# A change to a kernel

A Trainium2 kernel in raw Bass. Each change is traced through the code before it is run; then its result is given, and at the end why.

## The inputs

The reference program's inputs, by name, type and shape:

~~~text
x: float32 [16, 64, 512]
ctx_4096: float32 [16, 64, 512]
pos_BxS2: int32 [16, 64]
mask_BxSxS2_ik0: int32 [16, 64, 64]
mask_1x1xSxS2_ff0: float32 [1, 1, 64, 64]
g_xattn: float32 [2]
g_ffn: float32 [2]
L0_xattn_Wq: float32 [512, 4096]
L0_xattn_Wk: float32 [512, 1024]
L0_xattn_Wv: float32 [512, 1024]
L0_xattn_Wo: float32 [4096, 512]
L0_ffn_gate_w: float32 [16, 512]
L0_ffn_u: float32 [896, 512]
L0_ffn_g: float32 [896, 512]
L0_ffn_d: float32 [512, 896]
L1_xattn_Wq: float32 [4096, 512]
L1_xattn_Wk: float32 [1024, 512]
L1_xattn_Wv: float32 [1024, 512]
L1_xattn_Wo: float32 [512, 4096]
L1_xattn_q_norm_w: float32 [128]
L1_xattn_k_norm_w: float32 [128]
L1_ffn_A: float32 [4, 16, 512]
L1_ffn_B: float32 [4, 512, 16]
L1_ffn_Wr: float32 [4, 512]
~~~

## The kernel

This version passes the check below. Parts that the changes do not touch are left out, as marked.

~~~python
from contextlib import ExitStack
import concourse.bass as bass
import numpy as np
from concourse import mybir
P = 128
B, S, E = 16, 64, 512
T = B * S
NT = T // P
KC = E // P
H, G, D = 32, 8, 128
J = H // G
GB = 4
NB = G // GB
BW = GB * D
HALF = T // 2
PAIRS = NT // 2
JS = J * S
QT = HALF // 2
WD = 2 * D
W0 = 3
SC = PAIRS * JS
QB = 32
NQ = SC // QB
# ... lines 24 to 29 left out
RG = NX + FI
LX, LR, LO = 4, 16, 512
LM = LX * LR
LN = LM + LX
# ... lines 34 to 40 left out
FR = mybir.dt.float32r
# ... lines 42 to 50 left out
def build(nc, x, ctx_t, pos, mask0, mask1, gate_in, wq0, wq1, wk0, wk1, wv0, wv1, wo0, wo1, up_t, rglu_t, down_t,
# ... lines 52 to 54 left out
    class Stage:
        def __init__(self, name, again=None, earlier=None):
            self.name, self.made, self.earlier = name, again.made if again else {}, earlier or {}
        def __getitem__(self, what):
            if what not in self.made:
                self.made[what] = stack.enter_context(nc.semaphore(f"{self.name}_{what}"))
# ... lines 61 to 63 left out
    def alloc(where, *buffers):
        return [where.enter_context(nc.sbuf_tensor(n, shape, dt)) for n, shape, dt in buffers]
    with stack:
        ps_q = [stack.enter_context(nc.psum_tensor(f"ps_q{i}", [P, 512], F32)) for i in range(2)]
        ps_s = stack.enter_context(nc.psum_tensor("ps_s", [P, SC], F32))
# ... lines 69 to 73 left out
        hT_hi, hT_lo = alloc(stack, ("hT_hi", [P, KC, T], FR), ("hT_lo", [P, KC, T], FR))
        with ExitStack() as a:
            wo_last_b1, = alloc(a, ("wo_last_b1", [P, 2, E], FR))
# ... lines 77 to 83 stand in the diff
            ("zero_b", [P, 1], F32))
        with ExitStack() as a:
# ... lines 86 to 91 left out
        mask_i, = alloc(stack, ("mask_i", [P, 2, PAIRS, 2, QB], I32))
        mask1_sb, qk_in, qk_w, _ = alloc(stack, ("mask1_sb", [P, 2, QB], F32), ("qk_in", [P, 2], F32), ("qk_w", [P, 1], F32),
# ... lines 94 to 106 left out
        with ExitStack() as a:
            _, l_lg, l_top, l_rep, l_ex, l_sum, l_rec, l_m, mT = alloc(
# ... lines 109 to 129 left out
        with ExitStack() as a:
            _, wo_last_a = alloc(a, ("pad_glu", [P, KC, RG], F32), ("wo_last_a", [P, 2, E], FR))
        with ExitStack() as a:
            _, sg, gu, hid = alloc(
                a, ("pad_gated", [P, 4, KC, P], F32), ("sg", [P, 2, FH], F32), ("gu", [P, 2, FH], F32),
                ("hid", [P, FI], F32))
        with ExitStack() as a:
            a_raw, b_raw, a_mean, gate_l = alloc(
                a, ("a_raw", [P, KC, LN], F32), ("b_raw", [P, LO], F32), ("a_mean", [P, LN], F32), ("gate_l", [P, 1], F32))
        with ExitStack() as a:
            _, t2_lo, t3_hi, t3_lo, s2_lo = alloc(
# ... lines 141 to 148 stand in the diff
            u_raw, = alloc(a, ("u_raw", [P, KC, FI], F32))
        with ExitStack() as here:
# ... lines 151 to 159 left out
            r_t, r_s, r_q = alloc(here, ("r_t", [P, SC // 2], F32), ("r_s", [P, NQ], F32), ("r_q", [P, NQ], F32))
# ... lines 161 to 163 left out
            kT, qT = alloc(here, ("kT", [P, 2, HALF], F32), ("qT", [P, 2, J, HALF], F32))
            with ExitStack() as a:
                q_t1, q_t2 = alloc(a, ("q_t1", [P, 2, HALF], F32), ("q_t2", [P, 2, HALF], F32))
            q_sq, _ = alloc(here, ("q_sq", [P, J, HALF], F32), ("pad_router", [P, 64], F32))
            mx_a, mx_c, sm_a, sm_c, p_rec = alloc(
# ... lines 169 to 175 stand in the diff
            dT_hi, dT_lo, _, uT_hi, uT_lo, hdT_hi, hdT_lo = alloc(
                here, ("dT_hi", [P, FT, E], FR), ("dT_lo", [P, FT, E], FR), ("pad_up", [P, T], F32), ("uT_hi", [P, KC, FI], FR),
# ... lines 178 to 194 left out
        ln_signals = {"sd": 2, "rs": 2} | dict.fromkeys(("stats", "moments", "normed", "transposed", "hi", "lo"), NT)
        att = [Stage("att")]
        att.append(Stage("att", att[0], att_signals))
        lns = [Stage("ln")]
# ... lines 199 to 220 left out
        def ln_sd(act, c, h, parts=HALVES):
            act.wait_ge(*c("moments", parts[h][1]))
            own = slice(*parts[h])
            nc.scalar.activation(ln_sd_sb[:, own], ln_mv[:, own, 1], ACT.Sqrt, bias=eps_ln[:, 0:1]).then_inc(c["sd"], 1)
        def ln_rs(dve, c, h, parts=HALVES):
            dve.wait_ge(*c("sd", h + 1))
            own = slice(*parts[h])
            nc.vector.reciprocal(ln_rs_sb[:, own], ln_sd_sb[:, own]).then_inc(c["rs"], 1)
        def ln_rs_act(act, c, h, parts=HALVES):
            act.wait_ge(*c("moments", parts[h][1]))
            own = slice(*parts[h])
            nc.scalar.activation(ln_sd_sb[:, own], ln_mv[:, own, 1], ACT.Ln, bias=eps_ln[:, 0:1]).then_inc(c["sd"], 1)
            act.wait_ge(*c("sd", h + 1))
            nc.scalar.activation(ln_rs_sb[:, own], ln_sd_sb[:, own], ACT.Exp, bias=zero_b[:, 0:1], scale=-0.5).then_inc(c["rs"], 1)
        def ln_norm(dve, c, i):
# ... lines 236 to 238 left out
                dve.wait_ge(*c("transposed", i - 1))
            nc.vector.tensor_scalar(ln_buf[:, i % 2, :], x_sb[:, i, :], ln_mv[:, i, 0:1], ln_rs_sb[:, i:i + 1],
# ... lines 241 to 250 stand in the diff
        def ln_high(act, c, i):
# ... lines 252 to 261 stand in the diff
            for i in range(PAIRS, NT):
                ln_low(dve, c, i)
# ... lines 264 to 270 left out
        def prep_sync(sp):
            c = prep
            for k in range(KC):
                sp.dma_start(kw_raw[0][:, k, :], wv0[0, :, k, :]).then_inc(kv[f"first{k}"], 16)
                sp.dma_start(c_raw[:, k, 0:HALF], ctx_t[0, k]).then_inc(c[f"ctx{k}"], 16)
            for k in range(KC):
                sp.dma_start(c_raw[:, k, HALF:T], ctx_t[1, k]).then_inc(c[f"ctx{KC + k}"], 16)
# ... lines 278 to 283 left out
        def prep_pool(pool):
# ... lines 285 to 289 left out
            nc.gpsimd.memset(eps_rms[:, :], D * EPS).then_inc(c["consts"], 1)
# ... lines 291 to 299 left out
        def prep_dve(dve):
# ... lines 301 to 306 left out
            nc.vector.tensor_tensor(pos_f[:, :], pos_f[:, :], pos_t[:, :], ALU.add).then_inc(c["pos_ok"], 1)
# ... lines 308 to 311 left out
            for m in range(2 * KC):
                k, half = m % KC, m // KC
                if half == 0:
                    dve.wait_ge(kv["w_hi"], k + 1)
                    nc.vector.tensor_tensor(kw_lo[0][:, k, :], kw_raw[0][:, k, :], kw_hi[0][:, k, :].bitcast(F32),
                                            ALU.subtract).then_inc(kv["w0_lo"], 1)
# ... lines 318 to 321 left out
                nc.vector.tensor_tensor(cT_lo[:, k, own], c_raw[:, k, own], cT_hi[:, k, own].bitcast(F32), ALU.subtract).then_inc(c["ctx_lo"], 1)
        def prep_act(act):
# ... lines 324 to 327 left out
            for m in range(2 * KC):
                k, half = m % KC, m // KC
                if half == 0:
                    act.wait_ge(kv[f"first{k}"], 16)
                    nc.scalar.activation(kw_hi[0][:, k, :], kw_raw[0][:, k, :], ACT.Copy).then_inc(kv["w_hi"], 1)
# ... lines 333 to 336 left out
                nc.scalar.activation(cT_hi[:, k, own], c_raw[:, k, own], ACT.Copy).then_inc(c["ctx_hi"], 1)
# ... lines 338 to 347 left out
        def tables_act(act, h):
            for kind in range(2):
                act.wait_ge(prep["tables_t"], 2 * h + kind + 1)
                nc.scalar.activation((cos_q, sin_q)[kind][:, h * HALF:(h + 1) * HALF], ps_b[2 + kind][:, :], ACT.Copy).then_inc(prep["tables"], 1)
# ... lines 352 to 440 left out
        def kv_pe(pe):
# ... lines 442 to 464 left out
            for n in range(LATE):
# ... lines 466 to 468 left out
                for i in range(NT) if n else range(4, NT):
# ... lines 470 to 478 left out
                    bank = kv_bank(n, i)
# ... lines 480 to 585 left out
        def kv_dve(dve):
            c = kv
            half_d = D // 2
            def rotate_key(cb, n, i):
                half = i % 2
                tok = slice(half * HALF, (half + 1) * HALF)
                bank = kv_banks[i % 4]
# ... lines 593 to 658 left out
        WOVEN_PARTS = ("a11", "s2", "s3", "a12", "s1", "a22", "s4")
        def woven_parts(name):
            rows, cols = {"a11": (0, 0), "a12": (1, 0), "s1": (0, 1), "a22": (1, 1)}.get(name, (0, 0))
# ... lines 662 to 669 left out
        def woven_high(act, gt, name):
            c = att[1]
            first = isinstance(gt, int) and gt == W0
# ... lines 673 to 684 left out
            f, hi, lo = woven_parts(name)
            nc.scalar.activation(hi, f, ACT.Copy).then_inc(c["woven_hi"], 1)
        def woven_low(pool, gt, name):
            c = att[1]
            pool.wait_ge(*c("woven_hi", 7 * (gt - W0) + WOVEN_PARTS.index(name) + 1))
            f, hi, lo = woven_parts(name)
            nc.gpsimd.tensor_tensor(lo, f, hi.bitcast(F32), ALU.subtract).then_inc(c["woven_lo"], 1)
# ... lines 692 to 706 left out
        def att_wq_low(pool, lay, g, j):
            c = att[lay]
            pool.wait_ge(*c("wq_hi", 4 * plain_turn(lay, g) + j + 1))
            nc.gpsimd.tensor_tensor(wq_lo[:, :, j * D:(j + 1) * D], wq_raw[:, :, j * D:(j + 1) * D],
                                    wq_hi[:, :, j * D:(j + 1) * D].bitcast(F32), ALU.subtract).then_inc(c["wq_lo"], 1)
# ... lines 712 to 745 left out
        def att_shift(eng, lay, u):
# ... lines 747 to 749 left out
            eng.tensor_tensor(sc, sc, wide(mx_c[:, :], QB), ALU.subtract).then_inc(c["s_shifted"], 1)
        def att_normalise(eng, lay, u):
# ... lines 752 to 754 left out
            eng.tensor_tensor(pr, pr, wide(p_rec[:, :], QB), ALU.mult).then_inc(c["p_normed"], 1)
        def att_probs_low(eng, lay, u):
            c = att[lay]
            eng.wait_ge(*c("p_hi", u + 1))
            eng.tensor_tensor(p_lo[:, :], turned_probs(lay, u)[:, :], p_hi[:, :].bitcast(F32), ALU.subtract).then_inc(c["p_lo"], 1)
        def att_sync(sp, lay):
# ... lines 761 to 763 left out
            def load_k(g, h):
                sp.dma_start(kT[:, h, :], kT_dram[lay, g, :, h * HALF:(h + 1) * HALF]).then_inc(c[f"k_in{h}"], 16)
# ... lines 766 to 841 left out
        def out_bank(u, t):
            late = isinstance(u, int) and u in (2 * G - 3, 2 * G - 2) and t == PAIRS - 1
# ... lines 844 to 850 left out
        def att_pe(pe, lay, beside):
            c = att[lay]
            def project(g, h, j):
# ... lines 854 to 863 left out
                else:
                    if (j == 0 and folded(u - 1) or j == 1) and not (isinstance(g, int) and u == 0):
                        pe.wait_ge(*c("ssq_t", u))
                    if j != 1 and not (isinstance(g, int) and n == 0):
                        pe.wait_ge(*c("q_rot", n if j == 0 else n - 1))
                bank = query_bank(lay, h, j)
# ... lines 870 to 873 left out
            def project_woven(g, h):
                u = 2 * g + h
                n = u - 2 * W0
                left = {name: woven_parts(name)[1:] for name in WOVEN_PARTS}
                tok = [slice(h * HALF + a * QT, h * HALF + (a + 1) * QT) for a in range(2)]
                own = slice(h * QT, (h + 1) * QT)
                tokens = lambda rows, a: (hT_hi[:, 2 * rows:2 * rows + 2, tok[a]], hT_lo[:, 2 * rows:2 * rows + 2, tok[a]])
                mixed = lambda hi, lo: (hi[:, :, own], lo[:, :, own])
                def product(bank, name, right, first, last_one=False):
                    if h == 0:
                        turn = 7 * (g - W0) + WOVEN_PARTS.index(name) + 1
                        pe.wait_ge(*c("woven_hi", turn))
                        pe.wait_ge(*c("woven_lo", turn))
                    l_hi, l_lo = left[name]
                    r_hi, r_lo = right
                    for q in range(2):
                        for k in range(2):
                            col = slice(q * D, (q + 1) * D)
                            dst, closes = bank[:, q * QT:(q + 1) * QT], last_one and (q, k) == (1, 1)
                            nc.tensor.matmul(dst, l_hi[:, k, col], r_hi[:, k, :], start=first and (q, k) == (0, 0), stop=False, skip_group_check=True)
                            nc.tensor.matmul(dst, l_hi[:, k, col], r_lo[:, k, :], start=False, stop=False, skip_group_check=True)
                            last = nc.tensor.matmul(dst, l_lo[:, k, col], r_hi[:, k, :], start=False, stop=closes, skip_group_check=True)
# ... lines 896 to 902 stand in the diff
                pe.wait_ge(*c("s_turned", u))
                product(ps_h[0], "s3", mixed(t3_hi, t3_lo), True).then_inc(c["product"], 1)
                pe.wait_ge(*c("copied", 2 * n + 1))
                product(ps_q[0], "a12", tokens(1, 0), False, True).then_inc(c["q_done"], 1)
                product(ps_h[1], "s1", mixed(t1_hi, t1_lo), True).then_inc(c["q_done"], 1)
# ... lines 908 to 911 left out
            def folded_sums(u, h):
                halves = q_sq.rearrange("p j (t c q) -> p c t j q", t=PAIRS, c=4)
                for k in range(4):
                    for r in range(2):
                        rows, cols = fold_part(r)
                        last = nc.tensor.matmul(sums_bank(h + r)[k * QB:(k + 1) * QB, cols], ones[rows, 0:QB],
                                                halves[rows, k, r * PAIRS // 2:(r + 1) * PAIRS // 2], start=True, stop=True)
                last.then_inc(c["ssq"], 1)
            def square_sums(u, h):
# ... lines 921 to 923 left out
                for k in range(4):
                    last = nc.tensor.matmul(sums_bank(h)[k * QB:(k + 1) * QB, :], ones[:, 0:QB], squares[:, k], start=True, stop=True)
                last.then_inc(c["ssq"], 1)
            def score(u, h, g):
# ... lines 928 to 931 left out
                pe.wait_ge(*c(f"k_in{h}", 16 * (g + 1)))
                if not (isinstance(u, int) and u == 0):
# ... lines 934 to 939 stand in the diff
                        last = nc.tensor.matmul(ps_s[par * S:(par + 1) * S, t * JS:(t + 1) * JS], kT[:, h, b:b + S], qT[:, h, :, b:b + S],
                                                start=True, stop=True)
                last.then_inc(c["scored"], 1)
            def values(u, h, g):
# ... lines 944 to 954 left out
                by_half = lay and not closing and not (isinstance(u, int) and u == 0)
                for half in range(2):
                    if by_half:
# ... lines 958 to 960 left out
                    for tt in range(2):
                        t = 2 * half + tt
                        cols = slice(t * JS, (t + 1) * JS)
                        for n, (v_part, p_part) in enumerate(((v_hi, p_hi), (v_hi, p_lo), (v_lo, p_hi))):
                            for par in range(2):
                                rows = slice(par * S, (par + 1) * S)
# ... lines 967 to 973 left out
            def project_out(u, h, g, t, ahead=None):
# ... lines 975 to 980 left out
                for j in range(J):
                    hi, lo = wo_parts(lay, g, j)
                    bank = out_bank(u, t)[:, :]
# ... lines 984 to 989 left out
            def step(g, h, do_project, do_score, do_finish, next_wq):
# ... lines 991 to 1036 left out
                        project_out(up, h, g - 1, t, us + 1 if t == PAIRS - 1 else None)
                    return
# ... lines 1039 to 1044 stand in the diff
                    score(us, 1 - h, g if h else g - 1)
                    if do_finish and values_ahead(lay, g, h):
# ... lines 1047 to 1069 left out
            if lay == 0:
                pe.wait_ge(*lns[0]("lo", NT))
            else:
                pe.wait_ge(*lns[2]("lo", PAIRS))
# ... lines 1074 to 1102 left out
        def att_act(act, lay, beside):
            c = att[lay]
            def wo_high(g, j):
# ... lines 1106 to 1108 left out
                nc.scalar.activation(wo_parts(lay, g, j)[0], wo_raw[:, j, :], ACT.Copy).then_inc(c["wo_hi"], 1)
            def queries(u, h, j):
# ... lines 1111 to 1113 left out
                bank = query_bank(lay, h, j)
                nc.scalar.activation(q_sq[:, j, :], bank[:, :], ACT.Square).then_inc(c["q_sq"], 1)
                if isinstance(u, int) and (u, j) == (0, J - 1):
                    ln_high(act, lns[2], NT - 1)
                nc.scalar.activation(qT[:, h, j, :], bank[:, :], ACT.Copy).then_inc(c["q_rot"], 1)
            def norms(u):
# ... lines 1120 to 1151 stand in the diff
                                     scale=1.0 if lay else Q_SCALE).then_inc(c["p_exp"], 1)
            def probs_high(u):
# ... lines 1154 to 1156 left out
                nc.scalar.activation(p_hi[:, :], turned_probs(lay, u)[:, :], ACT.Copy).then_inc(c["p_hi"], 1)
            def out_high(u, n):
# ... lines 1159 to 1162 left out
                nc.scalar.activation(o_hi[:, 2 * half:2 * half + 2, :, par * S:(par + 1) * S],
                                     ps_b[n].rearrange("p (t j q) -> p t j q", t=2, j=J), ACT.Copy).then_inc(c["o_hi"], 1)
            def output_copy(u, t):
# ... lines 1166 to 1169 left out
                nc.scalar.activation(wo_raw[:, t, :], ps_b[t][:, :], ACT.Copy, scale=gates[:, lay:lay + 1]).then_inc(c["y_added"], 1)
            def woven_step(g, h, next_wq):
                u, us, up = 2 * g + h, 2 * g + h - 1, 2 * g + h - 2
                n = u - 2 * W0
                building = builds_woven(lay, g, next_wq)
                heads = lambda bank: bank.rearrange("p (j t) -> p j t", j=2)
                early, late = slice(0, QT), slice(QT, HALF)
# ... lines 1177 to 1181 left out
                nc.scalar.activation(qT[:, h, 0:2, late], heads(ps_q[0]), ACT.Copy).then_inc(c["copied"], 1)
# ... lines 1183 to 1193 left out
                nc.scalar.activation(qT[:, h, 0:2, early], heads(ps_q[0]), ACT.Copy).then_inc(c["q_rot"], J)
                act.wait_ge(*c("q_done", 4 * u + 2))
                nc.scalar.activation(q_sq[:, 2:4, late], heads(ps_h[1]), ACT.Copy).then_inc(c["copied"], 1)
# ... lines 1197 to 1217 left out
            def mixed_high(hi, f, turn):
                act.wait_ge(*c("t_f", turn))
                nc.scalar.activation(hi[:, :, :], f[:, :, :], ACT.Copy).then_inc(c["t_hi"], 1)
            def step(g, h, do_project, do_score, do_finish, next_wq):
                uq, us, up = 2 * g + h, 2 * g + h - 1, 2 * g + h - 2
# ... lines 1223 to 1254 left out
                for j in range(J):
# ... lines 1256 to 1266 left out
                    if do_project and lay:
                        if not (isinstance(g, int) and (g, h, j) == (1, 0, 0)):
                            queries(uq, h, j)
                        if isinstance(g, int) and (g, h) == (0, 0):
                            wo_high(0, j)
                        if isinstance(g, int) and (g, h) == (0, 0) and j in (1, 2):
# ... lines 1273 to 1278 stand in the diff
                        elif j == 2:
                            woven_high(act, W0, "s2")
                        elif j == 3:
                            woven_high(act, W0, "s3")
                            woven_high(act, W0, "a12")
# ... lines 1284 to 1288 left out
                    for j in range(J):
                        wo_high(G - 1, j)
# ... lines 1291 to 1304 stand in the diff
                if lay == 0 and before_closing(lay, g, h):
                    output_copy(up, 0)
# ... lines 1307 to 1311 left out
                if second_first_scores(lay, g, h):
                    lora_mean_act(act)
                    queries(uq + 1, 0, 0)
# ... lines 1315 to 1339 left out
        def att_pool(pool, lay):
            c = att[lay]
            def wo_low(g, j):
                pool.wait_ge(*c("wo_hi", 4 * g + j + 1))
                hi, lo = wo_parts(lay, g, j)
                nc.gpsimd.tensor_tensor(lo, wo_raw[:, j, :], hi.bitcast(F32), ALU.subtract).then_inc(c["wo_lo"], 1)
            def rotate(u, h, j):
                pool.wait_ge(*c("q_read", 4 * u + j + 1))
# ... lines 1348 to 1369 stand in the diff
                n = u - 2 * W0
                building = builds_woven(lay, g, next_wq)
                late = slice(QT, HALF)
                if h == 0:
                    for name in WOVEN_PARTS[4:]:
                        woven_low(pool, g, name)
                    for j in range(J):
                        wo_low(g - 1, j)
                elif building:
                    woven_low(pool, g + 1, "a11")
                att_shift(pool, lay, u - 1)
                pool.wait_ge(*c("copied", 2 * n + 2))
                pool.wait_ge(*c("joined", 4 * n + 2))
# ... lines 1383 to 1388 stand in the diff
                if h == 0 and not (isinstance(g, int) and g == G - 2):
                    woven_first_sum(pool, g + 1)
# ... lines 1391 to 1399 stand in the diff
                        att_wq_low(pool, lay, g + 1, j)
            def step(g, h, do_project, do_score, do_finish, next_wq):
                uq, us = 2 * g + h, 2 * g + h - 1
                if woven(lay, g):
                    woven_step(g, h, next_wq)
                    return
# ... lines 1406 to 1448 stand in the diff
                    if do_project and lay == 0:
                        rotate(uq, h, j)
                def split(wo, wq):
                    for j in wo if do_finish and h == 0 and not (isinstance(g, int) and g == 1) else ():
                        wo_low(g - 1, j)
                    for j in wq if next_wq else ():
                        att_wq_low(pool, lay, g + 1, j)
# ... lines 1456 to 1526 left out
            else:
                for t in range(PAIRS - 1):
# ... lines 1529 to 1531 left out
                    nc.gpsimd.tensor_tensor(x_sb[:, PAIRS + t, :], x_sb[:, PAIRS + t, :], wo_raw[:, t, :], ALU.add).then_inc(c["x_part"], 1)
                pool.wait_ge(*c("p_lo", 2 * G))
        def att_dve(dve, lay, beside):
# ... lines 1535 to 1554 left out
            def turn_sums(u, h):
                dve.wait_ge(*c("ssq", u + 1))
                if folded(u):
                    early, late = fold_part(0)[1], fold_part(1)[1]
                    nc.vector.transpose(r_t[:, early], sums_bank(h)[:, early])
                    nc.vector.transpose(r_t[:, late], sums_bank(h + 1)[:, late]).then_inc(c["ssq_t"], 1)
                else:
                    nc.vector.transpose(r_t[:, :], sums_bank(h)[:, :]).then_inc(c["ssq_t"], 1)
                if folded(u) or isinstance(u, int) and u == 2 * G - 1:
                    return
                dve.wait_ge(*c("ssq_t", u + 1))
                if not (isinstance(u, int) and u == 0):
                    dve.wait_ge(*c("r_ln", u))
                sums_of = r_t.rearrange("p (n q) -> p n q", q=QB)
                for k in range(4):
                    for qh in range(2):
                        src = 2 * (k // 2) + qh
                        last = nc.vector.tensor_copy(r_s[k * QB:(k + 1) * QB, qh * NQ // 2:(qh + 1) * NQ // 2],
                                                     sums_of[src * QB:(src + 1) * QB, :, 0])
                        if isinstance(u, int) and u < 2 and (k, qh) == (0, 0):
                            last.then_inc(c["q_fold"], 4)
                last.then_inc(c["ssq_all"], 1)
            def fold_squares(u, pair):
                js = slice(2 * pair, 2 * pair + 2)
                dve.wait_ge(*c("q_sq", 4 * u + 2 * pair + 2))
                for r in range(2):
                    own, tok = fold_part(r)
                    other = fold_part(1 - r)[0]
                    nc.vector.tensor_tensor(q_sq[own, js, tok], q_sq[own, js, tok], q_sq[other, js, tok], ALU.add).then_inc(c["q_fold"], 1)
                    dve.wait_ge(*c("q_fold", 4 * u + 2 * pair + r + 1))
            def fold_woven(u, r):
# ... lines 1586 to 1588 left out
                nc.vector.tensor_tensor(q_sq[own, :, tok], q_sq[own, :, tok], q_sq[other, :, tok], ALU.add).then_inc(c["q_fold"], 2)
            def scale_scores(u):
                dve.wait_ge(*c("r_q", u + 1))
# ... lines 1592 to 1594 left out
                nc.vector.tensor_tensor(sc, sc, factors, ALU.mult).then_inc(c["s_scaled"], 1)
# ... lines 1596 to 1600 left out
            def part_maxima(u):
                dve.wait_ge(*c("s_masked", u + 1))
                nc.vector.tensor_reduce(mx_a[:, :], s_sb.rearrange("p (n k) -> p n k", k=QB), AX, ALU.max).then_inc(c["mx_part"], 1)
# ... lines 1604 to 1609 left out
            def sums(u):
                dve.wait_ge(*c("p_exp", u + 1))
                nc.vector.tensor_reduce(sm_a[:, :], p_sb.rearrange("p (n k) -> p n k", k=QB), AX, ALU.add).then_inc(c["sm_part"], 1)
                dve.wait_ge(*c("sm_part", u + 1))
                with_other(sm_c, sm_a, ALU.add).then_inc(c["sm_all"], 1)
                dve.wait_ge(*c("sm_all", u + 1))
                nc.vector.reciprocal(p_rec[:, :], sm_c[:, :]).then_inc(c["p_rec"], 1)
            def turn_probs(u):
                dve.wait_ge(*c("p_normed", u + 1))
                if lay == 0 and isinstance(u, int) and u == 0:
                    dve.wait_ge(kv["v_late"], LATE_SPILLS)
                nc.vector.transpose(turned_probs(lay, u)[:, :], p_sb[:, :]).then_inc(c["p_turned"], 1)
            def out_low(u, n):
                half, par = divmod(n, 2)
                dve.wait_ge(*c("o_hi", 4 * u + n + 1))
                part = (slice(None), slice(2 * half, 2 * half + 2), slice(None), slice(par * S, (par + 1) * S))
                nc.vector.tensor_tensor(o_lo[part], ps_b[n].rearrange("p (t j q) -> p t j q", t=2, j=J),
                                        o_hi[part].bitcast(F32), ALU.subtract).then_inc(c["o_lo"], 1)
            def add_output(u, h, t):
                n = 4 * u + t
                dve.wait_ge(*c("y_done", n + 1))
                if not (isinstance(u, int) and u == 0):
                    dve.wait_ge(*c("y_added", 4 * u if not (isinstance(u, int) and u == 2 * G - 2) else 4 * u - 4))
                i = h * PAIRS + t
                if lay == 0 and isinstance(u, int) and u == 2 * G - 1 and t < PAIRS - 1:
                    dve.wait_ge(c["x_part"], t + 1)
                nc.vector.scalar_tensor_tensor(x_sb[:, i, :], out_bank(u, t)[:, :], gates[:, lay:lay + 1], x_sb[:, i, :],
                                               ALU.mult, ALU.add).then_inc(c["y_added"], 1)
            def woven_step(g, h):
                u, us, up = 2 * g + h, 2 * g + h - 1, 2 * g + h - 2
                n = u - 2 * W0
                heads = lambda bank: bank.rearrange("p (j t) -> p j t", j=2)
                early, late = slice(0, QT), slice(QT, HALF)
# ... lines 1643 to 1649 stand in the diff
                dve.wait_ge(*c("product", 3 * n + 2))
# ... lines 1651 to 1658 left out
                dve.wait_ge(*c("q_done", 4 * u + 3))
                joined(qT[:, h, 2:4, early], ps_h[0], part_b).then_inc(c["joined"], 1)
# ... lines 1661 to 1675 stand in the diff
                    return
                if woven(lay, g):
                    woven_step(g, h)
                    return
                def rotated(j):
                    if do_project and lay == 0:
                        rotate(uq, h, j)
                def end(t):
                    if do_finish:
                        add_output(up, h, t)
                if first_scores(lay, g, h):
# ... lines 1687 to 1690 left out
                    sums(us)
# ... lines 1692 to 1752 left out
                if lay and do_score:
                    folding = do_project and folded(uq)
# ... lines 1755 to 1759 left out
                    if folding:
                        fold_squares(uq, 0)
                    out_low(up, 2)
                    out_low(up, 3)
                    sums(us)
                    end(0)
                    end(1)
                    turn_probs(us)
                    if folding:
# ... lines 1769 to 1774 stand in the diff
                    out_low(up, 0)
                    out_low(up, 1)
# ... lines 1777 to 1785 left out
                if do_score:
                    sums(us)
                end(1)
                end(2)
                if do_score:
                    turn_probs(us)
# ... lines 1792 to 1894 left out
        def split_parts(m):
            w, n = splits[m]
            raw, hi, lo = {"g": (g_raw, gT_hi, gT_lo), "u": (u_raw, uT_hi, uT_lo), "d": (d_raw, dT_hi, dT_lo)}[w]
# ... lines 1898 to 1903 left out
        def split_high(act, m):
# ... lines 1905 to 1915 left out
            raw, hi, lo = split_parts(m)
            nc.scalar.activation(hi, raw, ACT.Copy).then_inc(moe["w_hi"], 1)
        def split_low(pool, m):
            pool.wait_ge(moe["w_hi"], m + 1)
            raw, hi, lo = split_parts(m)
            nc.gpsimd.tensor_tensor(lo, raw, hi.bitcast(F32), ALU.subtract).then_inc(moe["w_lo"], 1)
# ... lines 1922 to 1928 left out
        def moe_pe(pe):
            c = moe
            def up(i, r, half, between=None):
                if i > 0:
                    pe.wait_ge(c["gu"], 2 * i + half - 1)
                if half == 0:
                    pe.wait_ge(*lns[1]("lo", i + 1))
# ... lines 1936 to 1953 left out
            def hidden_t(i):
                pe.wait_ge(c["hid"], 2 * i + 2)
                if i == 0:
                    pe.wait_ge(*lns[1]("lo", NT))
# ... lines 1958 to 1995 left out
            def first_turns():
                pe.wait_ge(c["hdT_lo"], 2 * (NT - 1))
                ln_turn(pe, lns[2], 0)
                ln_turn(pe, lns[2], 1)
            def last_hidden_t():
                pe.wait_ge(*lns[2]("lo", PAIRS))
                hidden_t(NT - 1)
            up(NT - 1, 1, 1, first_turns)
            ln_turn(pe, lns[2], 2)
            ln_turn(pe, lns[2], 3)
            down(NT - 2, 0, last_hidden_t)
            down(NT - 1, 1)
        def moe_act(act):
            c = moe
            def logits(i, r):
# ... lines 2011 to 2013 left out
                nc.scalar.activation(x_lg[:, r, :], ps_q[0][:, 0:NX], ACT.Copy).then_inc(c["x_lg"], 1)
            def tanh(i, r):
                act.wait_ge(c["x_mid"], i + 1)
                nc.scalar.activation(x_th[:, r, :], x_lg[:, r, :], ACT.Tanh, bias=x_mid[:, r:r + 1]).then_inc(c["x_th"], 1)
            def silu(i, half):
# ... lines 2019 to 2021 left out
                own = slice(NX, NX + FH) if half == 0 else slice(0, FH)
                nc.scalar.activation(sg[:, half, :], ps_q[half][:, own], ACT.Silu, bias=zero_b[:, 0:1]).then_inc(c["silu"], 1)
            def hidden_hi(i):
                for b, (n0, n1) in enumerate(((0, 4), (4, FT))):
# ... lines 2026 to 2029 left out
                    nc.scalar.activation(last_hidden(hT_hi, n0, n1) if own_home else hdT_hi[:, n0:n1, :], ps_h[b][:, 0:(n1 - n0) * P].rearrange("p (n t) -> p n t", t=P),
                                         ACT.Copy).then_inc(c["hdT_hi"], 1)
# ... lines 2032 to 2057 left out
            tanh(NT - 1, 1)
            hidden_hi(NT - 2)
# ... lines 2060 to 2065 stand in the diff
            ln_sd(act, lns[2], 1)
        def moe_pool(pool):
# ... lines 2068 to 2092 left out
        def moe_dve(dve):
            c = moe
            def route(i, r):
# ... lines 2096 to 2100 left out
                nc.vector.scalar_tensor_tensor(x_mid[:, r:r + 1], x_top[:, r, 0:1], x_top[:, r, 1:2], half_less[:, 0:1], ALU.add, ALU.mult).then_inc(c["x_mid"], 1)
# ... lines 2102 to 2108 left out
                nc.vector.scalar_tensor_tensor(x_w[:, r, :], x_th[:, r, :], 1.0, x_at[:, r, :], ALU.add, ALU.mult).then_inc(c["x_w"], 1)
# ... lines 2110 to 2115 left out
            def hidden_lo(i):
                for b, (n0, n1) in enumerate(((0, 4), (4, FT))):
                    dve.wait_ge(c["hdT_hi"], 2 * i + b + 1)
                    hi, lo = hdT_hi[:, n0:n1, :], hdT_lo[:, n0:n1, :]
                    if isinstance(i, int) and i == NT - 1:
                        hi, lo = last_hidden(hT_hi, n0, n1), last_hidden(hT_lo, n0, n1)
                    nc.vector.tensor_tensor(lo, ps_h[b][:, 0:(n1 - n0) * P].rearrange("p (n t) -> p n t", t=P),
                                            hi.bitcast(F32), ALU.subtract).then_inc(c["hdT_lo"], 1)
            def add_output(i, r):
                dve.wait_ge(c["down"], i + 1)
                xi = x_sb[:, bass.ds(i, 1), :].rearrange("p o e -> p (o e)")
                nc.vector.scalar_tensor_tensor(xi, ps_b[2 + r][:, :], gates[:, 2:3], xi, ALU.mult, ALU.add).then_inc(c["x_added"], 1)
# ... lines 2128 to 2196 left out
        def lora_mean_act(act):
            act.wait_ge(lora["a_sum"], 1)
            nc.scalar.activation(a_mean[:, :], ps_b[0][:, 0:LN], ACT.Copy, scale=-1.0 / E).then_inc(lora["a_mean"], 1)
        def lora_center(pool):
            pool.wait_ge(lora["a_mean"], 1)
            nc.gpsimd.tensor_tensor(a_raw[:, :, :], a_raw[:, :, :], a_mean[:, :].unsqueeze(1).to_broadcast([P, KC, LN]), ALU.add).then_inc(lora["a_c"], 1)
# ... lines 2203 to 2211 left out
        def lora_mid(pe, i):
# ... lines 2213 to 2215 left out
            bank = mid_banks[i // PAIRS]
# ... lines 2217 to 2225 left out
                (lora_turn if kind == "turn" else lora_mid)(nc.tensor, int(i))
# ... lines 2227 to 2256 left out
        def lora_pe(pe):
# ... lines 2258 to 2265 left out
            def deltas(h):
                pe.wait_ge(c["m_T"], h + 1)
                for pair in range(2):
# ... lines 2269 to 2271 left out
                    for part in range(2):
                        rows = slice(part * LM, (part + 1) * LM)
# ... lines 2274 to 2306 left out
        def lora_dve(dve):
# ... lines 2308 to 2338 left out
            def add_output(i):
                dve.wait_ge(c["delta"], i + 1)
                nc.vector.tensor_tensor(x_sb[:, i, :], delta_bank(i)[:, :], x_sb[:, i, :], ALU.add).then_inc(c["x_added"], 1)
# ... lines 2342 to 2374 left out
        def _(sp):
# ... lines 2376 to 2382 left out
        def _(pool):
# ... lines 2384 to 2389 left out
        def _(act):
# ... lines 2391 to 2397 left out
        def _(pe):
# ... lines 2399 to 2404 left out
        def _(dve):
# ... lines 2406 to 2450 left out
~~~

## The check

Each version is built for the chip and then run in the instruction-level simulator with its race detector on. The run must end, and the outputs must be finite and agree with the reference within bounds. A version can fail by a data race, a semaphore race, a deadlock, NaN or inf, wrong values, a read of memory that it has not written, or a refusal by the build. The simulator fills memory that was never written with NaN and refuses most reads of bytes that still belong to an earlier tile.

## Change 1, to the kernel above

~~~diff
--- before.py
+++ after.py
@@ -77,7 +77,7 @@
         with ExitStack() as a:
             t4_hi, t4_lo = alloc(a, ("t4_hi", [P, 2, HALF], FR), ("t4_lo", [P, 2, HALF], FR))
         with ExitStack() as a:
-            _, t4_f = alloc(a, ("pad_t4", [P, 2, HALF], F32), ("t4_f", [P, 2, HALF], F32))
+            b21_f, t4_f = alloc(a, ("b21_f", [P, 2, HALF], F32), ("t4_f", [P, 2, HALF], F32))
         cos_q, sin_q, ident, ones, gates_in, gates, eps_ln, eps_rms, zero_b = alloc(
             stack, ("cos_q", [P, T], F32), ("sin_q", [P, T], F32), ("ident", [P, P], F32), ("ones", [P, P], F32),
             ("gates_in", [P, 4], F32), ("gates", [P, 4], F32), ("eps_ln", [P, 1], F32), ("eps_rms", [P, 1], F32),
@@ -141,8 +141,8 @@
                 a, ("pad_adapters", [P, KC * LN + LO + LN + 4], F32), ("t2_lo", [P, 2, HALF], FR), ("t3_hi", [P, 2, HALF], FR),
                 ("t3_lo", [P, 2, HALF], FR), ("s2_lo", [P, 2, WD], FR))
         with ExitStack() as a:
-            _, t2_f, t3_t, t3_f = alloc(
-                a, ("pad_adapters_f", [P, KC * LN + LO + LN + 4], F32), ("t2_f", [P, 2, HALF], F32), ("t3_t", [P, 2, HALF], F32),
+            _, t2_f, _, t3_f = alloc(
+                a, ("pad_adapters_f", [P, KC * LN + LO + LN + 4], F32), ("t2_f", [P, 2, HALF], F32), ("pad_t3", [P, 2, HALF], F32),
                 ("t3_f", [P, 2, HALF], F32))
         alloc(stack, ("region_second", [P, 4 * KC * P + 4 * FH + FI], F32))
         with ExitStack() as a:
@@ -169,7 +169,7 @@
                 here, ("mx_a", [P, NQ], F32), ("mx_c", [P, NQ], F32), ("sm_a", [P, NQ], F32),
                 ("sm_c", [P, NQ], F32), ("p_rec", [P, NQ], F32))
             with ExitStack() as a:
-                t1_t, t1_f = alloc(a, ("t1_t", [P, 2, HALF], F32), ("t1_f", [P, 2, HALF], F32))
+                _, t1_f, b11_f = alloc(a, ("pad_t1", [P, 2, HALF], F32), ("t1_f", [P, 2, HALF], F32), ("b11_f", [P, 2, HALF], F32))
             t1_hi, t1_lo, t2_hi, s2_hi = alloc(here, ("t1_hi", [P, 2, HALF], FR), ("t1_lo", [P, 2, HALF], FR),
                                                ("t2_hi", [P, 2, HALF], FR), ("s2_hi", [P, 2, WD], FR))
         with ExitStack() as here:
@@ -241,10 +241,18 @@
                                     ALU.subtract, ALU.mult).then_inc(c["normed"], 1)
         def ln_bank(c, i):
             return ps_b[1] if c is lns[2] and i == NT - 1 else ps_h[i % 2]
+        def mixed_columns(i):
+            first = i // PAIRS * QT + i % 2 * P
+            return slice(first, first + P)
+        def mixed_bank_free(pe, i):
+            late = i // PAIRS * 2 + i % 2
+            pe.wait_ge(*((att[1]["t_hi"], late + 1) if i % PAIRS < 2 else (att[1]["t_f"], 2 * late + 2)))
         def ln_turn(pe, c, i):
             pe.wait_ge(*c("normed", i + 1))
             if i >= 2:
                 pe.wait_ge(*c("lo", i - 1))
+                if c is lns[2]:
+                    mixed_bank_free(pe, i - 2)
             for k in range(KC):
                 last = nc.tensor.transpose(ln_bank(c, i)[:, k * P:(k + 1) * P], ln_buf[:, i % 2, k * P:(k + 1) * P], ident[:, :])
             last.then_inc(c["transposed"], 1)
@@ -252,10 +260,23 @@
             act.wait_ge(*c("transposed", i + 1))
             nc.scalar.activation(hT_hi[:, :, i * P:(i + 1) * P], ln_bank(c, i).rearrange("p (k t) -> p k t", k=KC),
                                  ACT.Copy).then_inc(c["hi"], 1)
+        def mixed_front(act, i):
+            c = lns[2]
+            own, bank = mixed_columns(i), ln_bank(c, i).rearrange("p (k t) -> p k t", k=KC)
+            act.wait_ge(*c("lo", i + 1))
+            nc.scalar.activation(b11_f[:, :, own], bank[:, 0:2, :], ACT.Copy)
+            nc.scalar.activation(b21_f[:, :, own], bank[:, 2:4, :], ACT.Copy).then_inc(att[1]["t_hi"], 1)
         def ln_low(dve, c, i):
             dve.wait_ge(*c("hi", i + 1))
             nc.vector.tensor_tensor(hT_lo[:, :, i * P:(i + 1) * P], ln_bank(c, i).rearrange("p (k t) -> p k t", k=KC),
                                     hT_hi[:, :, i * P:(i + 1) * P].bitcast(F32), ALU.subtract).then_inc(c["lo"], 1)
+            if c is lns[2] and i % PAIRS >= 2:
+                own, bank = mixed_columns(i), ln_bank(c, i).rearrange("p (k t) -> p k t", k=KC)
+                late = i // PAIRS * 2 + i % 2
+                dve.wait_ge(att[1]["t_hi"], late + 1)
+                nc.vector.tensor_tensor(t1_f[:, :, own], bank[:, 0:2, :], b11_f[:, :, own], ALU.subtract).then_inc(att[1]["t_f"], 1)
+                dve.wait_ge(att[1]["t_f"], 2 * late + 1)
+                nc.vector.tensor_tensor(t2_f[:, :, own], bank[:, 2:4, :], t1_f[:, :, own], ALU.subtract).then_inc(att[1]["t_f"], 1)
         def ln_second(dve, c):
             for i in range(PAIRS, NT):
                 ln_norm(dve, c, i)
@@ -896,7 +917,7 @@
                     return last
                 pe.wait_ge(*c("ssq_t", u))
                 if h == 0:
-                    pe.wait_ge(*c("t_hi", 4))
+                    pe.wait_ge(*c("t_hi", 8))
                     pe.wait_ge(*c("t_lo", 4))
                 product(ps_q[0], "a11", tokens(0, 0), True).then_inc(c["product"], 1)
                 product(ps_q[1], "s2", mixed(t2_hi, t2_lo), True, True).then_inc(c["product"], 1)
@@ -934,6 +955,8 @@
                     pe.wait_ge(*c("s_turned", u))
                 elif lay:
                     pe.wait_ge(*lns[2]("lo", NT - 1))
+                    mixed_bank_free(pe, NT - 3)
+                    mixed_bank_free(pe, NT - 2)
                 for t in range(PAIRS):
                     for par in range(2):
                         b = (2 * t + par) * S
@@ -1039,6 +1062,7 @@
                 at_first = lay and isinstance(g, int) and (g, h) == (0, 0)
                 if second_first_scores(lay, g, h):
                     pe.wait_ge(*lns[2]("lo", NT))
+                    mixed_bank_free(pe, NT - 1)
                 if do_project:
                     project(g, h, 0)
                 if do_score and lay == 0:
@@ -1120,32 +1144,25 @@
                 if folded(u):
                     act.wait_ge(*c("ssq_t", u + 1))
                     act.wait_ge(*c("s_scaled", u))
-                    logarithms_by_quadrant().then_inc(c["r_ln"], 1)
+                    copies_by_quadrant()
                 else:
                     act.wait_ge(*c("ssq_all", u + 1 if u < 2 else u - 11))
                     if u:
                         act.wait_ge(*c("s_scaled", u))
-                    nc.scalar.activation(r_q[:, :], r_s[:, :], ACT.Ln, bias=eps_rms[:, 0:1]).then_inc(c["r_ln"], 1)
+                nc.scalar.activation(r_q[:, :], r_s[:, :], ACT.Ln, bias=eps_rms[:, 0:1]).then_inc(c["r_ln"], 1)
                 act.wait_ge(*c("r_ln", u + 1))
                 nc.scalar.activation(r_q[:, :], r_q[:, :], ACT.Exp, bias=zero_b[:, 0:1], scale=-0.5).then_inc(c["r_q"], 1)
-            def logarithms_by_quadrant():
-                sums_of = r_t.rearrange("p (n q) -> p n q", q=QB)
-                for k in range(4):
-                    for qh in range(2):
-                        src = 2 * (k // 2) + qh
-                        rows = slice(k * QB, (k + 1) * QB)
-                        last = nc.scalar.activation(r_q[rows, qh * NQ // 2:(qh + 1) * NQ // 2], sums_of[src * QB:(src + 1) * QB, :, 0],
-                                                    ACT.Ln, bias=eps_rms[rows, 0:1])
-                return last
-            def sums_by_quadrant(u):
-                act.wait_ge(*c("ssq_t", u + 1))
+            def copies_by_quadrant():
                 sums_of = r_t.rearrange("p (n q) -> p n q", q=QB)
                 for k in range(4):
                     for qh in range(2):
                         src = 2 * (k // 2) + qh
                         last = nc.scalar.activation(r_s[k * QB:(k + 1) * QB, qh * NQ // 2:(qh + 1) * NQ // 2],
                                                     sums_of[src * QB:(src + 1) * QB, :, 0], ACT.Copy)
-                last.then_inc(c["ssq_all"], 1)
+                return last
+            def sums_by_quadrant(u):
+                act.wait_ge(*c("ssq_t", u + 1))
+                copies_by_quadrant().then_inc(c["ssq_all"], 1)
             def exponentials(u):
                 act.wait_ge(*c("s_shifted", u + 1))
                 nc.scalar.activation(p_sb[:, :], s_sb[:, :], ACT.Exp, bias=zero_b[:, 0:1],
@@ -1273,6 +1290,8 @@
                             ln_high(act, lns[2], PAIRS + 2 * j - 2)
                             if j == 1:
                                 ln_high(act, lns[2], PAIRS + 1)
+                                mixed_front(act, PAIRS)
+                                mixed_front(act, PAIRS + 1)
                     if builds_woven(lay, g, next_wq):
                         if j == 1:
                             woven_high(act, W0, "a11")
@@ -1291,14 +1310,14 @@
                 if builds_woven(lay, g, next_wq):
                     for name in ("s1", "a22", "s4"):
                         woven_high(act, W0, name)
-                    mixed_high(t2_hi, t2_f, 8)
                     mixed_high(t4_hi, t4_f, 10)
                 elif next_wq:
                     att_wq_high(act, lay, g + 1, 3)
                 if lay and isinstance(g, int) and (g, h) == (1, 1):
-                    mixed_high(t1_hi, t1_f, 3)
+                    mixed_high(t1_hi, t1_f, 8)
+                    mixed_high(t2_hi, t2_f, 10)
                 if lay and isinstance(g, int) and (g, h) == (2, 0):
-                    mixed_high(t3_hi, t3_f, 6)
+                    mixed_high(t3_hi, t3_f, 9)
                 if last_step(lay, g, h):
                     sums_by_quadrant(us + 1)
                     norms(us + 1)
@@ -1348,22 +1367,8 @@
                 if isinstance(u, int) and (u, j) == (0, 0):
                     pool.wait_ge(kv["k_spilled"], 16 * KEY_SPILLS[4])
                 nc.gpsimd.tensor_tensor(qT[:, h, j, :], q_t1[:, j % 2, :], q_t2[:, j % 2, :], ALU.add).then_inc(c["q_rot"], 1)
-            quarters = lambda t, rows, a: t[:, 2 * rows:2 * rows + 2, :].rearrange("p k (h a t) -> p k h a t", h=2, a=2)[:, :, :, a, :].bitcast(F32)
-            by_half = lambda t: t.rearrange("p k (h t) -> p k h t", h=2)
-            def mixed_first(f, t, l, r):
-                pool.wait_ge(*lns[2]("lo", NT))
-                nc.gpsimd.tensor_tensor(by_half(f), quarters(hT_hi, *l), quarters(hT_hi, *r), ALU.subtract).then_inc(c["t_f"], 1)
-                nc.gpsimd.tensor_tensor(by_half(t), quarters(hT_lo, *l), quarters(hT_lo, *r), ALU.subtract).then_inc(c["t_f"], 1)
-            def mixed_joined(f, t, turn):
-                pool.wait_ge(*c("t_f", turn - 1))
-                nc.gpsimd.tensor_tensor(f[:, :, :], f[:, :, :], t[:, :, :], ALU.add).then_inc(c["t_f"], 1)
-            def mixed_next(f, l, r, turn, before):
-                pool.wait_ge(*c("t_f", before))
-                nc.gpsimd.tensor_tensor(by_half(f), quarters(hT_hi, *l), by_half(r), ALU.subtract).then_inc(c["t_f"], 1)
-                pool.wait_ge(*c("t_f", turn - 1))
-                nc.gpsimd.tensor_tensor(by_half(f), by_half(f), quarters(hT_lo, *l), ALU.add).then_inc(c["t_f"], 1)
             def mixed_low(lo, hi, f, turn):
-                pool.wait_ge(*c("t_hi", turn))
+                pool.wait_ge(*c("t_hi", 4 + turn))
                 nc.gpsimd.tensor_tensor(lo[:, :, :], f[:, :, :], hi[:, :, :].bitcast(F32), ALU.subtract).then_inc(c["t_lo"], 1)
             def woven_step(g, h, next_wq):
                 u = 2 * g + h
@@ -1383,6 +1388,7 @@
                 nc.gpsimd.tensor_tensor(qT[:, h, 2:4, late], qT[:, h, 2:4, late], q_sq[:, 2:4, late], ALU.add).then_inc(c["c22_made"], 1)
                 if h and building:
                     woven_last_sum(pool, g + 1)
+                    woven_low(pool, g + 1, "s2")
                 elif next_wq:
                     att_wq_low(pool, lay, g + 1, 0)
                 att_normalise(pool, lay, u - 1)
@@ -1391,9 +1397,8 @@
                     pool.wait_ge(*c("p_lo", u))
                     woven_next_sums(pool, g + 1)
                 elif building:
-                    woven_low(pool, g + 1, "s2")
+                    woven_low(pool, g + 1, "s3")
                     pool.wait_ge(*c("p_lo", u))
-                    woven_low(pool, g + 1, "s3")
                     woven_low(pool, g + 1, "a12")
                 elif next_wq:
                     for j in range(1, J):
@@ -1406,43 +1411,40 @@
                 if second_opening(lay, g, h):
                     att_normalise(pool, lay, us)
                     pool.wait_ge(*c("p_lo", us + 1))
-                    mixed_first(t1_f, t1_t, (0, 1), (0, 0))
+                    pool.wait_ge(*c("t_f", 8))
+                    nc.gpsimd.tensor_tensor(t3_f[:, :, :], t2_f[:, :, :], b11_f[:, :, :], ALU.subtract).then_inc(c["t_f"], 1)
+                    nc.gpsimd.tensor_tensor(t4_f[:, :, :], b21_f[:, :, :], t2_f[:, :, :], ALU.subtract).then_inc(c["t_f"], 1)
                     return
                 if lay and isinstance(g, int) and (g, h) == (1, 1):
                     att_wq_low(pool, lay, 2, 0)
                     att_wq_low(pool, lay, 2, 1)
                     att_shift(pool, lay, us)
-                    mixed_joined(t1_f, t1_t, 3)
+                    att_wq_low(pool, lay, 2, 2)
                     att_normalise(pool, lay, us)
-                    att_wq_low(pool, lay, 2, 2)
+                    att_wq_low(pool, lay, 2, 3)
                     pool.wait_ge(*c("p_lo", us + 1))
-                    att_wq_low(pool, lay, 2, 3)
-                    mixed_first(t3_f, t3_t, (1, 1), (0, 1))
+                    mixed_low(t1_lo, t1_hi, t1_f, 1)
+                    mixed_low(t2_lo, t2_hi, t2_f, 2)
                     return
                 if lay and isinstance(g, int) and (g, h) == (2, 0):
                     for j in range(J):
                         wo_low(1, j)
                     att_shift(pool, lay, us)
-                    mixed_joined(t3_f, t3_t, 6)
                     att_normalise(pool, lay, us)
                     woven_first_sum(pool, W0)
                     pool.wait_ge(*c("p_lo", us + 1))
-                    mixed_next(t2_f, (1, 1), t1_f, 8, 3)
+                    mixed_low(t3_lo, t3_hi, t3_f, 3)
                     woven_next_sums(pool, W0)
                     return
                 if builds_woven(lay, g, next_wq):
-                    mixed_low(t1_lo, t1_hi, t1_f, 1)
                     woven_low(pool, W0, "a11")
                     att_shift(pool, lay, us)
                     woven_last_sum(pool, W0)
-                    mixed_next(t4_f, (1, 0), t2_f, 10, 8)
+                    woven_low(pool, W0, "s2")
                     att_normalise(pool, lay, us)
-                    woven_low(pool, W0, "s2")
+                    woven_low(pool, W0, "s3")
                     pool.wait_ge(*c("p_lo", us + 1))
-                    mixed_low(t3_lo, t3_hi, t3_f, 2)
-                    mixed_low(t2_lo, t2_hi, t2_f, 3)
                     mixed_low(t4_lo, t4_hi, t4_f, 4)
-                    woven_low(pool, W0, "s3")
                     woven_low(pool, W0, "a12")
                     return
                 def added(j):
@@ -1643,7 +1645,6 @@
                 part_b, part_d = qT[:, h, 0:2, late], qT[:, h, 2:4, late]
                 def joined(out, bank, part):
                     return nc.vector.tensor_tensor(out, heads(bank), part, ALU.add)
-                turn_sums(us, 1 - h)
                 turn_scores(us, 1 - h)
                 scale_scores(us)
                 dve.wait_ge(*c("copied", 2 * n + 1))
@@ -1661,15 +1662,18 @@
                 out_low(up, 2)
                 dve.wait_ge(*c("q_done", 4 * u + 4))
                 joined(part_b, ps_h[1], part_b).then_inc(c["joined"], 1)
+                sums(us)
                 out_low(up, 3)
-                sums(us)
                 add_output(up, h, 0)
+                turn_probs(us)
                 fold_woven(u, 0)
-                turn_probs(us)
                 fold_woven(u, 1)
                 att_probs_low(dve, lay, us)
-                for t in range(1, PAIRS):
-                    add_output(up, h, t)
+                add_output(up, h, 1)
+                add_output(up, h, 2)
+                if not (isinstance(g, int) and h):
+                    turn_sums(u, h)
+                add_output(up, h, 3)
             def step(g, h, do_project, do_score, do_finish, next_wq):
                 uq, us, up = 2 * g + h, 2 * g + h - 1, 2 * g + h - 2
                 if before_closing(lay, g, h):
@@ -1769,6 +1773,8 @@
                         fold_squares(uq, 1)
                     att_probs_low(dve, lay, us)
                     end(2)
+                    if isinstance(g, int) and (g, h) == (W0 - 1, 1):
+                        turn_sums(uq, h)
                     end(3)
                     return
                 if do_finish:
@@ -2060,6 +2066,9 @@
             silu(NT - 1, 1)
             for i in range(PAIRS):
                 ln_high(act, lns[2], i)
+                if i == 1:
+                    mixed_front(act, 0)
+                    mixed_front(act, 1)
             hidden_hi(NT - 1)
             for j in range(J):
                 att_wq_high(act, 1, 0, j)
~~~

### Trace

1. Hunks in order.
- Allocation: `b21_f` takes the place of `pad_t4`; `t3_t` becomes padding; `t1_t` becomes padding and `b11_f` follows `t1_f`.
- LN helpers: `mixed_columns`, `mixed_bank_free`, and an extra PE wait in `ln_turn`.
- `mixed_front` (ACT, reads the LN bank, `t_hi`); `ln_low` gains two DVE reads of the LN bank (`t_f`) for tiles 2, 3, 6, 7.
- PE: `t_hi` 4 becomes 8; `score` and the `second_first_scores` step gain `mixed_bank_free`.
- ACT: `logarithms_by_quadrant` becomes copies into `r_s` followed by one Ln. `mixed_front` calls for tiles 4, 5 are added, and `mixed_high` turns are renumbered.
- Pool: mixed helpers are removed; t3 and t4 are made at the second opening; `mixed_low` and `woven_low` calls move.
- DVE: `turn_sums` moves from the start of a woven step to near the end of the step before, with its own call at (2,1); `sums` and `turn_probs` shift.
- `moe_act`: `mixed_front` for tiles 0, 1 after `ln_high` 1.

2. Overlays. `b21_f` is 4 KiB at `cos_q`, and `t4_hi` shares those bytes. The last read of `b21_f` makes `t4_f` (`t_f` 10), and `mixed_high(t4_hi, t4_f, 10)` waits for it. `b11_f` lies under `t2_hi`, written after `t_f` 10; the last `b11_f` read is `t_f` 9. `t1_lo`, `t2_lo`, `t3_lo` and `t4_lo` are written in place over their `f`, each after its `hi`. What else occupies the `t2_f` and `t1_f` bytes at the end of the MoE stage is in left-out lines.

3. Values and indices. PAIRS = 4, QT = 256. `mixed_columns`: tiles 0, 1, 4, 5 give 0, 128, 256, 384, and tiles 2, 3, 6, 7 give the same. t1 = B12 − B11, t2 = B22 − t1, t3 = t2 − B11 = B22 − B12, t4 = B21 − t2. These equal the removed formulas, so the algebra holds.

4. Counts. `t_hi`: four fronts, then t1 (5), t2 (6), t3 (7), t4 (8). `mixed_low` waits `4 + turn`, that is 5 to 8, in the same order. `t_f`: two for each of four late tiles gives 8, then t3 is 9 and t4 is 10. ACT waits 8, 10, 9, 10. `t_lo` still reaches 4. Each counter's increments are chained, so no wait is met early.

5. Does the front loop deadlock? For tiles 4 to 7 the DVE runs all norms, then all lows. `ln_low(4)` and `ln_low(5)` need `hi` 5 and 6, which ACT issues before `mixed_front(4)`. `ln_turn(6)` needs `lo` 5 and `t_hi` 3, both reachable. `ln_turn(4)` and `ln_turn(5)` need `t_f` 2 and 4, set by `ln_low(2)` and `ln_low(3)`. In the MoE stage `ln_turn(3)` already needed `lo` 2, so `ln_low(1)` does not hang on later work. No cycle is visible.

6. ACT and DVE on one bank. `mixed_front` waits `lo` i+1, so DVE has finished that tile's subtraction. A next DVE read of that bank waits for the PE, which waits for `t_hi`. The bank pair stays apart here.

7. Every PE writer that may follow the late reads needs listing. `ln_low(3)` is now three DVE instructions on `ps_h[1]` (3 % 2 = 1). The first writes `hT_lo` and carries `.then_inc(c["lo"], 1)`, which brings `lo` to 4. The second makes `t1_f` from `bank[:, 0:2, :]` after `t_hi` 2. The third makes `t2_f` from `bank[:, 2:4, :]` after `t_f` 3, and brings `t_f` to 4. So `lo` 4 no longer means that `ps_h[1]` is free; only `t_f` 4 does.

8. Who relies on `lo` 4? `ln_turn(5)` has the extra wait on `t_f` 4. `last_hidden_t` does not: it reads `pe.wait_ge(*lns[2]("lo", PAIRS))`, then `hidden_t(NT - 1)`. The diff leaves it alone. The hidden turn lands in `ps_h`: `hidden_hi` and `hidden_lo` both read `ps_h[b][:, 0:(n1 - n0) * P]` for b = 0 and 1. So after `lo` 4 the PE is free to write `ps_h[0]` and then `ps_h[1]`.

9. Does another wait close that? `ps_h[0]` is covered: tile 2's `t2_f` completes earlier on the DVE's FIFO than the `lo` 4 increment. For `ps_h[1]`, `hidden_t` prints `pe.wait_ge(c["hid"], 2 * i + 2)`, 16 for the last tile. `hid` comes from the gate whose last `silu` ACT issues before any `ln_high` of `lns[2]`; its maker is left out. It would cover only if it ran on DVE after `ln_low(3)`, or waited, itself or through others, for that last read or later DVE work, but then the separate `lo` PAIRS wait would be unneeded. `hdT_lo` 14 was met already in `first_turns`. The PE's program order puts `down(NT - 2, 0, last_hidden_t)` after `ln_turn(3)`, and that turn is what fills the bank being read, so it does not help. Nothing printed orders PE's write of `ps_h[1]` after the `t1_f` and `t2_f` reads.

10. Consequence. The Trainium skill's PSUM page says TensorE writing and VectorE reading one bank × quadrant at once is a collision that the hardware does not arbitrate. It is also a plain write-after-read conflict: the late reads could see hidden-layer values instead of tile 3.

11. Remaining places. `turn_sums`: (2,1) now turns u = 5; dynamic woven steps turn their own u. A static step with h = 1 leaves its u to the following generic step, whose call is left out. `r_t` is safe, since `scale_scores(us)` in the same step waits `r_q`, after ACT's copies of `r_t`. Its wait on `ssq` u+1 before `add_output` 3 depends on PE lines left out.

12. `norms`: `copies_by_quadrant` writes `r_s` and Ln then reads it on ACT, with no semaphore between them in the folded branch. The removed code wrote `r_q` and waited `r_ln` before the Exp; here that wait follows the Ln. The Trainium skill measures a stale same-engine read for an ACT accumulator output used as the next `scale`, and calls queues FIFO. This is a second unguarded dependency, met later, in the folded steps of layer 1.

13. Pool's earlier `att_wq_low(pool, lay, 2, 2)` and `woven_low` "s2" now stand before `att_normalise`. Their ACT partners at (1, 1) and (2, 1) stand in the j loop, and the place of `probs_high` is left out, so no cycle can be shown.

14. Weighing. Counts, algebra and overlays agree. The first fault met is at the end of the MoE stage: `last_hidden_t` still takes `lo` PAIRS as the release of `ps_h[1]` while two new DVE reads follow that increment. The unguarded `r_s` read comes after it. A data race is the forecast.

Verdict before the run: it fails with a data race (chance of passing: 9 in 100).

### Result

The version failed with a data race.

~~~text
PsumBankConflict: PSUM bank conflict (core 0): PE WRITE(ps_s) and the earlier DVE READ(ps_s) both use PSUM bank 3, partitions 0-31, and nothing orders them: the earlier instruction is DVE instruction #867 and engine PE is only synchronized with DVE instructions through #866.
Prior Instruction I-9291 : DVE TensorTensor wait:S[att_t_hi]>=2 out=[dt.float32@t1_f_set+128:[[1024, 128], [512, 2], [1, 128]]] in=[dt.float32@ps_s_set+512:[[1024, 128], [1, 256]], dt.float32@b11_f_set+128:[[1024, 128], [512, 2], [1, 128]]] op=AluOpType.subtract  update:S[att_t_f]++1
Current Instruction I-5710 :  PE Matmult out=[dt.float32@ps_s_set+512:[[1024, 128], [1, 128]]] in=[dt.float32@ident_set:[[128, 128], [1, 128]], dt.float32@hid_set+512:[[896, 128], [1, 128]]] start_tensor_calc=True stop_tensor_calc=True is_transpose=True tile_size=(128, 128) tile_position=(0, 0) 
~~~

## Trying a fix

Steps 7 to 9 found it: DVE #867 reads `ps_s`+512 after `att_t_hi` 2 (`ln_low(3)` making `t1_f`), while PE is synchronized only through #866. I-5710 is the hidden turn into that bank 3. Step 12's unordered `r_s` read is mended too.

~~~diff
--- before.py
+++ after.py
@@ -1145,5 +1145,6 @@
                     act.wait_ge(*c("ssq_t", u + 1))
                     act.wait_ge(*c("s_scaled", u))
-                    copies_by_quadrant()
+                    copies_by_quadrant().then_inc(c[f"ssq_copied{lay}"], 1)
+                    act.wait_ge(*c(f"ssq_copied{lay}", u - 1))
                 else:
                     act.wait_ge(*c("ssq_all", u + 1 if u < 2 else u - 11))
@@ -2006,4 +2007,5 @@
             def last_hidden_t():
                 pe.wait_ge(*lns[2]("lo", PAIRS))
+                mixed_bank_free(pe, PAIRS - 1)
                 hidden_t(NT - 1)
             up(NT - 1, 1, 1, first_turns)
~~~

`mixed_bank_free(pe, 3)` waits for `t_f` 4, the last late read of `ps_h[1]`; ACT's two fronts come before it, so no cycle shows. Folded turns are likely 2 to 13, since turn 14 waits for `ssq_all` 3, so `u - 1` counts the copies. New risks are the semaphore budget, the left-out offset code, buffer overlays under the early `b11_f` and `t1_f` writes, and the left-out order around `turn_sums`. Chance of passing: 66 in 100.

The patched version passed the check.

The patched version passed, which bears out the `t_f` 4 wait before `hidden_t(NT - 1)`; it was not run on a chip. That hunk cures the reported conflict. Its wait stands before the whole of `hidden_t(NT - 1)`, so it also holds back the turn into `ps_h[0]`, which step 9 found free already. The `r_s` hunk was not tested alone, so the run does not prove that it was needed. Its count `u - 1` rests on the left-out `folded`, a guess that the try marks as likely.

## Why change 1 failed

The deciding rule stands in the message and in the Trainium skill on PSUM: a TensorE write and a VectorE read of one bank and quadrant must be ordered, because the hardware does not arbitrate. Before the change the `hT_lo` subtraction, which carries the `lo` increment, was the last reader of the bank, so `lo` 4 was enough. If the two overlap, a chip is harmed too: an error status, wrong reads or overwritten data.

The trace in hindsight. The forecast was right. Steps 7 to 9 decided it, and they hold. Step 9 rested partly on the left-out maker of `hid`; the message settles that it gives no order.

Step 12's suspected second fault, `copies_by_quadrant()` followed by Ln on `r_s` with no wait, was not reported in the failing run, so no message confirms it. The patched version puts a semaphore between the two, and its pass does not show whether the check would have refused them without it. The doubts in steps 11 and 13, about orders in left-out lines, end without a deadlock in the simulator pass, and the patch leaves those lines alone.

To carry over. When a change adds reads of a PSUM bank after the instruction whose semaphore released it, list every later writer of that bank, including those of another stage, and check that each is ordered after the new last reader, by its own wait or through a chain of others.
